# A change to a kernel

A Trainium2 kernel in Tile for eight cores. Each change is traced through the code before it is run; then its result is given, and at the end why.

## The inputs

From the reference program:

~~~python
kernel_name = 'mk_seq_preln_d1_jaxref_r4_77cb8c'
_drawn_inputs = setup_float32
def setup_float32(seed: int=0):
    np.random.seed(seed)
    _w = jnp.asarray
    def _L0_attn_setup():
        import jax, jax.numpy as jnp
        import numpy as np
        BLOCK = 64
        EPS = 1e-06
        def _silu(x):
            return x * jax.nn.sigmoid(x)
        key = jax.random.key(0)
        k1, k2, k3, k4 = jax.random.split(key, 4)
        embed_dim, hidden_dim = (512, 512)
        b, n, h = (2, 1024, 16)
        x = jax.random.normal(k1, (b, n, embed_dim), dtype=jnp.float32)
        slope_rate = jax.random.uniform(k2, (h, 1, 1), dtype=jnp.float32, minval=0.01, maxval=1.0)
        W_qkvu = jax.random.normal(k3, (4 * hidden_dim, embed_dim), dtype=jnp.float32) / np.sqrt(embed_dim)
        W_out = jax.random.normal(k4, (embed_dim, hidden_dim), dtype=jnp.float32) / np.sqrt(hidden_dim)
        return {'x': x, 'slope_rate': slope_rate, 'W_qkvu': W_qkvu, 'W_out': W_out}
    _L0_attn_in = _L0_attn_setup()
    def _L0_ffn_setup():
        import jax, jax.numpy as jnp
        import numpy as np
        HIDDEN = 512
        INTER = 1408
        B, S = (2, 512)
        def _ternary(key, shape):
            return jax.random.randint(key, shape, -1, 2).astype(jnp.float32)
        key = jax.random.key(0)
        ks = jax.random.split(key, 7)
        x = jax.random.normal(ks[0], (B, S, HIDDEN), dtype=jnp.float32)
        gate_w = _ternary(ks[1], (INTER, HIDDEN))
        up_w = _ternary(ks[2], (INTER, HIDDEN))
        down_w = _ternary(ks[3], (HIDDEN, INTER))
        gate_s = jax.random.uniform(ks[4], (INTER,), minval=0.01, maxval=0.1, dtype=jnp.float32)
        up_s = jax.random.uniform(ks[5], (INTER,), minval=0.01, maxval=0.1, dtype=jnp.float32)
        down_s = jax.random.uniform(ks[6], (HIDDEN,), minval=0.01, maxval=0.1, dtype=jnp.float32)
        return {'x': x, 'gate_w': gate_w, 'up_w': up_w, 'down_w': down_w, 'gate_s': gate_s, 'up_s': up_s, 'down_s': down_s}
    _L0_ffn_in = _L0_ffn_setup()
    _d = {'L0_attn_x': _L0_attn_in['x'], 'L0_attn_slope_rate': _L0_attn_in['slope_rate'], 'L0_attn_W_qkvu': _L0_attn_in['W_qkvu'], 'L0_attn_W_out': _L0_attn_in['W_out'], 'L0_ffn_gate_w': _L0_ffn_in['gate_w'], 'L0_ffn_up_w': _L0_ffn_in['up_w'], 'L0_ffn_down_w': _L0_ffn_in['down_w'], 'L0_ffn_gate_s': _L0_ffn_in['gate_s'], 'L0_ffn_up_s': _L0_ffn_in['up_s'], 'L0_ffn_down_s': _L0_ffn_in['down_s']}
    _x0 = _d['L0_attn_x']
    _d['L0_attn_x'] = jax.random.normal(jax.random.fold_in(jax.random.key(0), 1), (4, 1024, 512), dtype=_x0.dtype)
    del _x0
    return _d
def setup_float32(seed=0):
    import zlib
    import numpy as np
    out = dict(_drawn_inputs(seed))
    spreads = {}
    factors = {}
    for name, (base, spread) in spreads.items():
        noise = np.random.default_rng([zlib.crc32(name.encode()), seed]).standard_normal(out[name].shape)
        drawn = base * np.exp(spread * noise) if base else spread * noise
        out[name] = jnp.asarray(drawn.astype(out[name].dtype))
    for name, factor in factors.items():
        out[name] = (out[name] * factor).astype(out[name].dtype)
    return out
def setup_inputs():
    return {k: jnp.asarray(v).astype(jnp.bfloat16) for k, v in setup_float32(0).items()}
~~~

## The kernel

This version passes the check below.

~~~python
from contextlib import ExitStack
from concourse import bass, mybir
from concourse.libnrt import PhysicalAddress, logical_to_physical_core_id
from concourse.replica_groups import get_dma_mask_from_physical
BF = mybir.dt.bfloat16
F32 = mybir.dt.float32
ALU = mybir.AluOpType
ACT = mybir.ActivationFunctionType
POOL = mybir.EngineType.Pool
SP = mybir.EngineType.SP
ALL8 = ("core_a", "core_b", "hbm")
ARMS = 256
ENGINES = {mybir.EngineType.PE, mybir.EngineType.Activation, mybir.EngineType.DVE, POOL, SP}
def input_shard_spec():
    return {
        "L0_attn_x": (("core_a", "core_b"), "hbm", None),
        "L0_attn_W_out": (ALL8, None),
        "L0_ffn_gate_w": (None, ("core_b", "hbm")),
        "L0_ffn_up_w": (None, ("core_b", "hbm")),
        "L0_ffn_down_w": (ALL8, None),
        "L0_ffn_down_s": (ALL8,),
    }
def peer_of(arm, rank):
    logical = arm.logical - arm.logical % 8 + rank
    phys = logical_to_physical_core_id(logical, arm.node_id_4)
    return PhysicalAddress.from_phys(phys, arm.node_id_4)
def kernel(tc, ins, outs):
    nc = tc.nc
    out = outs[0]
    x_in = ins["L0_attn_x"]
    slope = ins["L0_attn_slope_rate"]
    wqkvu = ins["L0_attn_W_qkvu"]
    wout = ins["L0_attn_W_out"]
    gw, uw, dw = ins["L0_ffn_gate_w"], ins["L0_ffn_up_w"], ins["L0_ffn_down_w"]
    gs, us, ds_ = ins["L0_ffn_gate_s"], ins["L0_ffn_up_s"], ins["L0_ffn_down_s"]
    with ExitStack() as es:
        cp = es.enter_context(tc.sbuf_pool(name="const", bufs=1))
        wp = es.enter_context(tc.sbuf_pool(name="work", bufs=4))
        pool = es.enter_context(tc.psum_pool(name="ps", bufs=1))
        pp, sp, st = [0, 1, 2], [3, 4, 5, 6], [7]
        def ct(shape, dt, name, tag=None):
            return cp.tile(shape, dt, name=name, tag=tag or name)
        def ps(dt=F32, ring=pp):
            b = ring.pop(0)
            ring.append(b)
            return pool.tile([128, 512 if dt == F32 else 1024], dt, name="ps", tag=f"b{b}")
        ev1 = ct([128, 8, 768], BF, "ev1")
        ev2 = ct([128, 8, 1664], BF, "ev2")
        ev3 = ct([128, 8, 704], BF, "ev3")
        mine1 = ct([128, 768], BF, "mine1")
        mine2 = ct([128, 1664], BF, "mine2")
        mine3 = ct([128, 704], BF, "mine3")
        sin = ct([128, 128], BF, "sin")
        pieces = [(0, 0, 512), (1, 0, 512), (2, 0, 512), (3, 0, 256), (3, 256, 256)]
        gath = [ct([128, 8, n], BF, f"gath{i}") for i, (_, _, n) in enumerate(pieces)]
        nc.gpsimd.memset(sin[:], 0.0)
        cc = es.enter_context(
            tc.collective(
                replica_groups=[list(range(8))],
                shared_outs=[ev1[:], ev2[:], ev3[:], sin[:]] + [g[:] for g in gath],
                sems=5 + len(pieces),
            )
        )
        s_w1, s_w2, s_w3, s_st, s_l2, *s_g = cc.sems
        es.enter_context(tc.manual_schedule(engines=ENGINES))
        groups = "R p f -> S p R f"
        wz = ct([128, 512], BF, "wz")
        nc.vector.memset(wz[:], 0.0)
        pw = ps(ring=st)
        def warm_pe(n):
            for _ in range(n):
                nc.tensor.matmul(pw[:], lhsT=wz[:, 0:128], rhs=wz[:], start=True, stop=True)
        warm_pe(9)
        nhalf = ct([128, 1], F32, "nhalf")
        nc.vector.memset(nhalf[:], -0.5)
        ones = ct([128, 1], BF, "ones")
        nc.vector.memset(ones[:], 1.0)
        warm = ct([128, 1], F32, "warm")
        nc.scalar.activation(warm[:], nhalf[:], ACT.Exp)
        xs = ct([128, 4, 512], BF, "xs")
        xv = x_in[0].rearrange("(t p) f -> p t f", p=128)
        wk_n = ct([128, 4, 512], BF, "wk_n")
        wq_n = ct([128, 512], BF, "wq_n")
        kview = wqkvu[512:1024, :].rearrange("(m p) f -> p m f", p=128)
        slb = ct([128, 16], BF, "slb")
        fd = ct([16, 256], BF, "fd")
        mask = ct([128, 16, 128], BF, "mask")
        dtab = ct([128, 4, 130], BF, "dtab")
        vu = ct([128, 512], BF, "vu")
        wqs = ct([64, 512], BF, "wqs")
        nc.sync.dma_start(xs[:, 0, :], xv[:, 0, :])
        nc.sync.dma_start(
            slb[:], slope[:, :, :].rearrange("h a b -> (h a b)").partition_broadcast(128)
        )
        nc.sync.dma_start(xs[:, 1, :], xv[:, 1, :])
        nc.sync.dma_start(wk_n[:, 1:3, :], kview[:, 1:3, :])
        nc.sync.dma_start(xs[:, 2:4, :], xv[:, 2:4, :])
        for arm in tc.SwitchCoreId([SP], n=ARMS):
            r = arm.logical % 8
            nc.sync.dma_start(vu[:], wqkvu[1024 + r * 128 : 1152 + r * 128, :])
            for h in range(2):
                nc.sync.dma_start(
                    wqs[32 * h : 32 * h + 32, :],
                    wqkvu[384 * h : 384 * h + 256, :].rearrange("(g r i) f -> g r i f", g=2, r=8)[:, r, :, :])
        nc.sync.dma_start(wk_n[:, 3, :], kview[:, 3, :])
        ident = ct([128, 128], BF, "ident")
        nc.gpsimd.memset(ident[:], 0.0)
        nc.gpsimd.affine_select(
            out=ident[:], in_=ident[:], compare_op=ALU.not_equal, fill=1.0,
            base=0, pattern=[[-1, 128]], channel_multiplier=1,
        )
        dist = ct([16, 129], F32, "dist")
        nc.gpsimd.iota(dist[:], pattern=[[-1, 129]], base=128, channel_multiplier=0,
                       allow_small_or_imprecise_dtypes=True)
        nc.gpsimd.memset(fd[:, 129:256], 0.0)
        nslh = ct([16, 1], F32, "nslh")
        slsq = ct([16, 16], F32, "slsq")
        nc.vector.scalar_tensor_tensor(slsq[:], slb[0:16, :], -1.0, ident[0:16, 0:16],
                                       ALU.mult, ALU.mult, accum_out=nslh[:])
        nc.scalar.activation(fd[:, 0:129], dist[:], ACT.Exp, scale=nslh[:])
        fdd = tc.dram_tile([16, 256], BF, name="fdd")
        nc.sync.dma_start(fdd[:], fd[:])
        nc.sync.dma_start(wq_n[:], wqkvu[256:384, :])
        gu_n = ct([128, 11, 128], BF, "gu_n")
        wo_n = ct([64, 512], BF, "wo_n")
        nc.sync.dma_start(wo_n[:], wout[:, :])
        dw_n = ct([64, 1408], BF, "dw_n")
        gus = ct([22, 128], BF, "gus")
        dsc = ct([64, 1], BF, "dsc")
        def load_mask(g0, g1):
            src = fdd[:]
            nc.sync.dma_start(
                mask[:, 4 * g0 : 4 * g1, :],
                bass.AP(src.tensor, src.offset + 4 * g0 * 256 + 1,
                        [[1, 128], [256, 4 * (g1 - g0)], [1, 128]]))
        load_mask(2, 3)
        src = fdd[:]
        for j in range(4):
            nc.sync.dma_start(
                dtab[32 * j : 32 * j + 32, :, :],
                bass.AP(src.tensor, src.offset + j * 256, [[0, 32], [1024, 4], [1, 130]]))
        load_mask(1, 2)
        for arm in tc.SwitchCoreId([SP], n=ARMS):
            r = arm.logical % 8
            nc.sync.dma_start(gu_n[:], (gw if r < 4 else uw)[:, :].rearrange("(j p) f -> p j f", p=128))
        load_mask(3, 4)
        load_mask(0, 1)
        nc.sync.dma_start(dsc[:], ds_[:].unsqueeze(1))
        nc.sync.dma_start(dw_n[:], dw[:, :])
        nc.sync.dma_start(gus[0:11, :], gs[:].rearrange("(j p) -> j p", p=128))
        nc.sync.dma_start(gus[11:22, :], us[:].rearrange("(j p) -> j p", p=128))
        lamh = ct([128, 16], F32, "lamh")
        lam = ct([128, 4, 4], F32, "lam")
        base = ct([128, 16], F32, "base")
        nc.vector.memset(base[:], 0.36787944117144233)
        def chunk_decay():
            nc.gpsimd.tensor_scalar_mul(lamh[:], slb[:], 128.0)
            nc.gpsimd.tensor_tensor(lamh[:], base[:], lamh[:], ALU.pow)
            nc.gpsimd.memset(lam[:, 0, :], 1.0)
            for j in range(4):
                sl_ = slice(32 * j, 32 * j + 32)
                nc.gpsimd.tensor_copy(
                    lam[sl_, 1, :], lamh[:].rearrange("p (g j) -> p j g", j=4)[sl_, j, :])
            for c in (2, 3):
                nc.gpsimd.tensor_tensor(lam[:, c, :], lam[:, c - 1, :], lam[:, 1, :], ALU.mult)
        warm2 = ct([128, 1], F32, "warm2")
        nc.scalar.activation(warm2[:], nhalf[:], ACT.Silu)
        def evac(eng, dst, src):
            if eng == "v":
                nc.vector.tensor_copy(dst, src)
            else:
                nc.scalar.copy(dst, src)
        def transpose4(src, dst, eng, pool=None):
            p = ps(BF, pool or pp)
            for k in range(4):
                nc.tensor.transpose(
                    p[:, k * 128 : k * 128 + 128], src[:, k * 128 : k * 128 + 128], ident[:]
                )
            evac(eng, dst, p[:, 0:512].rearrange("p (k f) -> p k f", k=4))
        def ln_stats(src):
            bn = wp.tile([128, 1, 6], F32, name="bn", tag="bn")
            nc.vector.bn_stats(bn[:, 0, :], src)
            return ln_final(bn)
        def ln_final(bn):
            mv = wp.tile([128, 2], F32, name="mv", tag="mv")
            rs = wp.tile([128, 1], F32, name="rs", tag="rs")
            nc.vector.bn_aggr(mv[:], bn[:])
            nc.gpsimd.tensor_scalar_add(rs[:], mv[:, 1:2], 1e-5)
            nc.gpsimd.tensor_tensor(rs[:], rs[:], nhalf[:], ALU.pow)
            return mv, rs
        def ln_apply(src, mv, rs):
            xn = wp.tile([128, 512], BF, name="xn", tag="xn")
            nc.vector.tensor_scalar(xn[:], src, mv[:, 0:1], rs[:], ALU.subtract, ALU.mult)
            return xn
        xTh = [ct([128, 4, 256], BF, f"xT{h}") for h in range(2)]
        def xT(k, t0, t1):
            return xTh[t0 // 2][:, k, (t0 % 2) * 128 : (t0 % 2 + t1 - t0) * 128]
        def xT_dst(t):
            return xTh[t // 2][:, :, (t % 2) * 128 : (t % 2 + 1) * 128]
        wkT = ct([128, 4, 512], BF, "wkT")
        wqT = [ct([128, 4, 128], BF, f"wqT{g}") for g in range(4)]
        msl = [slice(m * 128, m * 128 + 128) for m in range(4)]
        def transk(m):
            transpose4(wk_n[:, m, :], wkT[:, :, msl[m]], "s", sp)
        s1 = [None] * 4
        s1[0] = ln_stats(xs[:, 0, :])
        s1[1] = ln_stats(xs[:, 1, :])
        xn0 = ln_apply(xs[:, 0, :], *s1[0])
        s1[2] = ln_stats(xs[:, 2, :])
        xn1 = ln_apply(xs[:, 1, :], *s1[1])
        s1[3] = ln_stats(xs[:, 3, :])
        transk(2)
        transpose4(xn0, xT_dst(0), "s")
        transk(1)
        pm = ps(BF)
        for k in range(4):
            nc.tensor.transpose(pm[:, msl[k]], vu[:, msl[k]], ident[:])
        transpose4(xn1, xT_dst(1), "v")
        xn2 = ln_apply(xs[:, 2, :], *s1[2])
        p = pm
        for k in range(4):
            nc.tensor.transpose(p[:, 512 + k * 64 : 576 + k * 64], wqs[:, msl[k]], ident[0:64, 0:64])
        nc.scalar.copy(mine1[:], p[:, 0:768])
        inc1 = cc.remote_dma_broadcast_einops(ev1[:], mine1[:], remote_sem=s_w1, repeat=groups)
        cc.wait_inc(s_w1, inc1, acquire=[ev1[:]])
        transpose4(wq_n, wqT[2][:], "s", sp)
        transk(3)
        xn3 = ln_apply(xs[:, 3, :], *s1[3])
        chunk_decay()
        kT = ct([128, 4, 512], BF, "kT")
        qT = ct([128, 4, 512], BF, "qT")
        qd = ct([128, 4, 512], BF, "qd")
        uT = [ct([128, 4, 256], BF, f"uT{h}") for h in range(2)]
        vN = ct([128, 4, 512], BF, "vN")
        kd = ct([128, 4, 512], BF, "kd")
        def wk_at(g, k):
            return wkT[:, k, msl[g]]
        def wq_at(g, k):
            return wqT[g][:, k, :]
        def gather(dst, n):
            nc.vector.tensor_copy(
                dst.rearrange("p k (r i) -> p r k i", r=8),
                ev1[:, :, 512:768].rearrange("p r (k g i) -> p r g k i", k=4, g=4)[:, :, n, :, :])
        def wq_gather(g):
            gather(wqT[g][:], {0: 0, 1: 1, 3: 2}[g])
        def proj_mm(p, w, g, t0, t1):
            for k in range(4):
                nc.tensor.matmul(p[:, t0 * 128 : t1 * 128], lhsT=w(g, k),
                                 rhs=xT(k, t0, t1), start=k == 0, stop=k == 3)
        def proj(w, dst, g):
            p = ps()
            proj_mm(p, w, g, 0, 2)
            proj_mm(p, w, g, 2, 4)
            nc.scalar.activation(dst[:, g, :], p[:], ACT.Silu)
        def qdecay(g, eng=nc.gpsimd):
            eng.tensor_tensor(
                qd[:, g, :].rearrange("p (c m) -> p c m", c=4),
                qT[:, g, :].rearrange("p (c m) -> p c m", c=4),
                dtab[:, g, 127::-1].unsqueeze(1).to_broadcast([128, 4, 128]), ALU.mult)
        gusT = ct([128, 22], F32, "gusT")
        dsf = ct([64, 1], F32, "dsf")
        dd = ct([64, 64], BF, "dd")
        def share_out():
            p = ps(ring=st)
            for k in range(4):
                nc.tensor.matmul(p[:, k * 64 : k * 64 + 64], lhsT=wo_n[:, msl[k]],
                                 rhs=ident[0:64, 0:64], start=True, stop=True)
            nc.scalar.copy(mine2[:, 1408:1664], p[:, 0:256])
        def share2():
            for j0, j1 in ((0, 6), (6, 11)):
                p = ps(BF)
                for j in range(j0, j1):
                    nc.tensor.transpose(p[:, (j - j0) * 128 : (j - j0) * 128 + 128],
                                        gu_n[:, j, :], ident[:])
                nc.scalar.copy(mine2[:, j0 * 128 : j1 * 128], p[:, 0 : (j1 - j0) * 128])
            inc2 = cc.remote_dma_broadcast_einops(ev2[:], mine2[:], remote_sem=s_w2, repeat=groups,
                                                  local_sem=s_l2)
            cc.wait_inc(s_w2, inc2, acquire=[ev2[:]])
        def ffn_scales():
            p = ps(BF)
            nc.tensor.transpose(p[:, 0:22], gus[:], ident[0:22, 0:22])
            nc.scalar.copy(gusT[:], p[:, 0:22])
        def share3():
            res = []
            for j0, j1 in ((0, 8), (8, 11)):
                p = ps()
                for j in range(j0, j1):
                    nc.tensor.matmul(p[:, (j - j0) * 64 : (j - j0) * 64 + 64],
                                     lhsT=dw_n[:, j * 128 : j * 128 + 128],
                                     rhs=dd[:], start=True, stop=True)
                res.append((p, j0, j1))
            return res
        def send3():
            inc3 = cc.remote_dma_broadcast_einops(ev3[:], mine3[:], remote_sem=s_w3, repeat=groups)
            cc.wait_inc(s_w3, inc3, acquire=[ev3[:]])
        P = [None] * 16
        def scores(g, mid=None):
            banks = [ps(ring=sp) for _ in range(4)]
            for c in range(4):
                for j in range(4):
                    sl_ = slice(32 * j, 32 * j + 32)
                    nc.tensor.matmul(banks[j][:, msl[c]], lhsT=kT[sl_, g, msl[c]],
                                     rhs=qT[sl_, g, msl[c]], start=True, stop=True)
            for j in range(4):
                pt = cp.tile([128, 4, 128], BF, name="P", tag=f"P{4 * g + j}")
                src = banks[j][:].rearrange("p (c m) -> p c m", c=4)
                if j == 3:
                    raw = wp.tile([128, 4, 128], BF, name="raw", tag="raw", bufs=4)
                    nc.scalar.copy(raw[:], src)
                    src = raw[:]
                nc.vector.tensor_tensor(
                    pt[:], src, mask[:, 4 * g + j, ::-1].unsqueeze(1).to_broadcast([128, 4, 128]),
                    ALU.mult)
                P[4 * g + j] = pt
                if mid and j == 1:
                    mid()
        def vproj(t):
            p = ps()
            for k in range(4):
                nc.tensor.matmul(p[:], lhsT=xT(k, t, t + 1), rhs=ev1[:, 0:4, msl[k]],
                                 start=k == 0, stop=k == 3)
            nc.scalar.copy(vN[:, t, :], p[:])
        kdT = ct([128, 4, 512], BF, "kdT")
        def kdecay(g):
            nc.gpsimd.tensor_tensor(
                kdT[:, g, :].rearrange("p (c m) -> p c m", c=4),
                kT[:, g, :].rearrange("p (c m) -> p c m", c=4),
                dtab[:, g, 1:129].unsqueeze(1).to_broadcast([128, 4, 128]), ALU.mult)
        def ktrans(t, ring=pp):
            p = ps(BF, ring)
            for i in range(2):
                for g in range(4):
                    nc.tensor.transpose(p[:, i * 512 + g * 128 : i * 512 + g * 128 + 128],
                                        kdT[:, g, msl[t + i]], ident[:])
            nc.scalar.copy(kd[:, t : t + 2, :], p[:].rearrange("p (t f) -> p t f", t=2))
        pk0, pq0, pk1 = ps(), ps(), ps()
        proj_mm(pk0, wk_at, 2, 0, 2)
        transpose4(xn2, xT_dst(2), "v", sp)
        proj_mm(pk1, wk_at, 1, 0, 2)
        transpose4(xn3, xT_dst(3), "v", sp)
        proj_mm(pq0, wq_at, 2, 0, 2)
        proj_mm(pk0, wk_at, 2, 2, 4)
        nc.scalar.activation(kT[:, 2, :], pk0[:], ACT.Silu)
        proj_mm(pq0, wq_at, 2, 2, 4)
        nc.scalar.activation(qT[:, 2, :], pq0[:], ACT.Silu)
        proj_mm(pk1, wk_at, 1, 2, 4)
        nc.scalar.activation(kT[:, 1, :], pk1[:], ACT.Silu)
        del pk0, pq0, pk1
        L = ct([128, 4, 128], F32, "L")
        fs = ct([128, 128], BF, "fs")
        tmp = ct([128, 128], F32, "tmp")
        def b3(a):
            return a.rearrange("p (g e) -> p g e", g=4)
        pa = None
        def states(c):
            for g in range(4):
                for j in range(4):
                    h = 4 * g + j
                    nc.tensor.matmul(
                        pa[32 * j : 32 * j + 32, c * 128 + g * 32 : c * 128 + g * 32 + 32],
                        lhsT=kd[:, c, h * 32 : h * 32 + 32], rhs=vN[:, c, h * 32 : h * 32 + 32],
                        start=True, stop=True)
        lam1 = lam[:, 1, :].unsqueeze(2).to_broadcast([128, 4, 32])
        def chain_mul(c):
            nc.vector.tensor_tensor(b3(tmp[:]), b3(L[:, c, :]), lam1, ALU.mult)
        def chain(c):
            if c == 0:
                nc.vector.tensor_copy(L[:, 1, :], pa[:, msl[0]])
            else:
                dst = L[:, c + 1, :] if c < 3 else fs[:]
                nc.vector.tensor_tensor(dst, tmp[:], pa[:, msl[c]], ALU.add)
            if c < 3:
                chain_mul(c + 1)
        def uproj(half, g):
            p = ps()
            for k in range(4):
                nc.tensor.matmul(p[:, 0:256], lhsT=ev1[:, 4 + g, msl[k]], rhs=xTh[half][:, k, :],
                                 start=k == 0, stop=k == 3)
            nc.scalar.mul(uT[half][:, g, :], p[:, 0:256], 512.0 ** 0.5)
        kdecay(2)
        kdecay(1)
        share_out()
        scores(2, lambda: wq_gather(1))
        proj(wk_at, kT, 3)
        kdecay(3)
        vproj(0)
        proj(wq_at, qT, 1)
        gather(wkT[:, :, 0:128], 3)
        wq_gather(3)
        wq_gather(0)
        proj(wk_at, kT, 0)
        kdecay(0)
        scores(1)
        proj(wq_at, qT, 3)
        share2()
        qdecay(2)
        qdecay(1)
        ktrans(0, st)
        pa = ps(ring=st)
        vproj(1)
        scores(3)
        qdecay(3)
        states(0)
        chain(0)
        ktrans(2)
        nc.gpsimd.tensor_copy(dsf[:], dsc[:])
        nc.gpsimd.tensor_scalar_mul(dd[:], ident[0:64, 0:64], dsf[:, 0:1])
        vproj(2)
        vproj(3)
        states(1)
        states(2)
        chain(1)
        chain(2)
        proj(wq_at, qT, 0)
        uproj(0, 0)
        states(3)
        chain(3)
        for arm in tc.SwitchCoreId([POOL], n=ARMS):
            r = arm.logical % 8
            if r % 2 == 0:
                to = peer_of(arm, r + 1)
                cc.remote_dma(sin[:], fs[:], remote_sem=s_st, pid=to.pnc, routing_id=to.rid,
                              dma_engine_mask=get_dma_mask_from_physical(arm.pa.phys, to.phys))
            else:
                cc.wait_inc(s_st, 16, acquire=[sin[:]])
        cc.wait_inc(s_l2, nc.gpsimd.remote_dma_broadcast_local_sem_inc,
                    acquire_for_writing=[mine2[:]], block_collective=True)
        qdecay(0, nc.vector)
        scores(0)
        for g in range(1, 4):
            uproj(0, g)
        uproj(1, 0)
        S = ct([128, 4, 128], F32, "S")
        Sb = ct([128, 4, 128], BF, "Sb")
        def scaled_state():
          nc.vector.tensor_tensor(
            S[:, 1:4, :].rearrange("p c (g e) -> p c g e", g=4),
            b3(sin[:]).unsqueeze(1).to_broadcast([128, 3, 4, 32]),
            lam[:, 1:4, :].unsqueeze(3).to_broadcast([128, 3, 4, 32]), ALU.mult)
        def total_state():
          nc.vector.tensor_tensor(Sb[:, 1:4, :], S[:, 1:4, :], L[:, 1:4, :], ALU.add)
        def part(t, c0, n):
            return t[:].rearrange("p a b -> p (a b)")[:, c0 * 512 : c0 * 512 + n * 4].rearrange(
                "p (a b) -> p a b", a=4)
        uo = [part(wk_n, c, 128) for c in range(4)]
        osq = [mask[:, 4 * c : 4 * c + 4, :] for c in range(4)]
        x1 = ct([128, 4, 512], F32, "x1")
        x2T = [part(wkT, t, 128) for t in range(4)]
        p0a, p0b = ps(ring=sp), ps(ring=st)
        po = [None] + [ps(ring=sp) for _ in range(3)]
        def po_at(c, g):
            if c:
                return po[c][:, msl[g]]
            return (p0a if g < 2 else p0b)[:, msl[g % 2]]
        def av(c):
            for g in range(4):
                for j in range(4):
                    h = 4 * g + j
                    nc.tensor.matmul(po_at(c, g)[32 * j : 32 * j + 32],
                                     lhsT=vN[:, c, h * 32 : h * 32 + 32], rhs=P[h][:, c, :],
                                     start=g == 0 or (c == 0 and g == 2), stop=False)
        def inter(c):
            for g in range(4):
                for j in range(4):
                    sl_ = slice(32 * j, 32 * j + 32)
                    nc.tensor.matmul(po_at(c, g)[sl_],
                                     lhsT=(Sb[:, c, :] if c else sin[:])[sl_, g * 32 : g * 32 + 32], rhs=qd[sl_, g, msl[c]],
                                     start=False, stop=g == 3 or (c == 0 and g == 1),
                                     tile_position=(32 * j, 32 * j))
        def halves(c):
            if c:
                return [(slice(0, 4), po[c][:].rearrange("p (g m) -> p g m", g=4))]
            return [(slice(0, 2), p0a[:, 0:256].rearrange("p (g m) -> p g m", g=2)),
                    (slice(2, 4), p0b[:, 0:256].rearrange("p (g m) -> p g m", g=2))]
        def square(c, h=0):
            gs_, pv = halves(c)[h]
            nc.scalar.activation(osq[c][:, gs_, :], pv, ACT.Square)
        def gated(c, h=0):
            gs_, pv = halves(c)[h]
            nc.vector.tensor_tensor(uo[c][:, gs_, :], pv, uT[c // 2][:, gs_, msl[c % 2]], ALU.mult)
        rmss = [None] * 4
        def rms(t):
            pr = ps()
            for g in range(4):
                nc.tensor.matmul(pr[:, 0:1], lhsT=osq[t][:, g, :], rhs=ones[:],
                                 start=g == 0, stop=g == 3)
            r = wp.tile([128, 1], F32, name="rms", tag="rms")
            nc.vector.tensor_scalar_add(r[:], pr[:, 0:1], 512e-6)
            nc.gpsimd.tensor_tensor(r[:], r[:], nhalf[:], ALU.pow)
            rmss[t] = r
        lnd = [None] * 4
        def outproj(t, c0=0, n=512, pool=None):
            p = ps(ring=pool or pp)
            for g in range(4):
                a = 1408 + g * 64
                nc.tensor.matmul(p[:, 0:n], lhsT=uo[t][:, g, :],
                                 rhs=ev2[:, c0 // 64 : (c0 + n) // 64, a : a + 64],
                                 start=g == 0, stop=g == 3)
            return p
        def resid(t, p, c0=0, n=512):
            nc.vector.scalar_tensor_tensor(x1[:, t, c0 : c0 + n], p[:, 0:n], rmss[t][:],
                                           xs[:, t, c0 : c0 + n], ALU.mult, ALU.add)
        def stats2(t):
            lnd[t] = ln_stats(x1[:, t, :])
        def ln2(t):
            lnd[t] = ln_apply(x1[:, t, :], *lnd[t])
        def ln2_act(t):
            mv, rs = lnd[t]
            xn = wp.tile([128, 512], BF, name="xn", tag="xn")
            nb = wp.tile([128, 1], F32, name="nb", tag="nb")
            nc.gpsimd.tensor_tensor(nb[:], mv[:, 0:1], rs[:], ALU.mult)
            nc.gpsimd.tensor_scalar_mul(nb[:], nb[:], -1.0)
            nc.scalar.activation(xn[:], x1[:, t, :], ACT.Identity, bias=nb[:], scale=rs[:])
            lnd[t] = xn
        def trans2(t):
            transpose4(lnd[t], x2T[t], "s")
        av(0)
        av(1)
        scaled_state()
        inter(0)
        gated(0, 0)
        square(0, 1)
        gated(0, 1)
        square(0, 0)
        total_state()
        uproj(1, 1)
        ffn_scales()
        rms(0)
        q0a = outproj(0, 0, 256, st)
        q0b = outproj(0, 256, 256)
        inter(1)
        square(1)
        av(2)
        inter(2)
        square(2)
        av(3)
        inter(3)
        square(3)
        bn0 = wp.tile([128, 2, 6], F32, name="bn0", tag="bn0")
        resid(0, q0a, 0, 256)
        nc.vector.bn_stats(bn0[:, 0, :], x1[:, 0, 0:256])
        resid(0, q0b, 256, 256)
        nc.vector.bn_stats(bn0[:, 1, :], x1[:, 0, 256:512])
        lnd[0] = ln_final(bn0)
        gated(1)
        uproj(1, 2)
        uproj(1, 3)
        shares = share3()
        ln2(0)
        rms(1)
        gated(2)
        transpose4(lnd[0], x2T[0], "s", st)
        p1a = outproj(1, 0, 256, sp)
        p1b = outproj(1, 256, 256, sp)
        gated(3)
        for p, j0, j1 in shares:
            nc.scalar.copy(mine3[:, j0 * 64 : j1 * 64], p[:, 0 : (j1 - j0) * 64])
        send3()
        sp.insert(2, 7)
        hd = [ct([128, 11, 128], BF, f"hd{t}") for t in range(4)]
        def gate_up(t, j):
            p = ps(ring=pp if t == 0 and j in (3, 4) else sp)
            for w in range(2):
                for k in range(4):
                    nc.tensor.matmul(p[:, msl[w]],
                                     lhsT=ev2[:, 4 * w + k, j * 128 : j * 128 + 128],
                                     rhs=x2T[t][:, k, :], start=k == 0, stop=k == 3)
            sg = wp.tile([128, 128], BF, name="sg", tag="sg")
            nc.scalar.activation(sg[:], p[:, 0:128], ACT.Silu, scale=gusT[:, j : j + 1])
            nc.vector.scalar_tensor_tensor(hd[t][:, j, :], p[:, 128:256], gusT[:, 11 + j : 12 + j],
                                           sg[:], ALU.mult, ALU.mult)
        pend = {}
        ov = out[:, :, :].rearrange("b (h t p) f -> p t (b h) f", h=2, t=4)
        def down(i):
            t, c0, n = pieces[i]
            p = ps()
            for j in range(11):
                nc.tensor.matmul(p[:, 0:n], lhsT=hd[t][:, j, :],
                                 rhs=ev3[:, c0 // 64 : (c0 + n) // 64, j * 64 : j * 64 + 64],
                                 start=j == 0, stop=j == 10)
                if t < 3 and j == 6:
                    trans2(t + 1)
            y = wp.tile([128, n], BF, name="y", tag=f"y{i}", bufs=1)
            nc.vector.tensor_tensor(y[:], p[:, 0:n], x1[:, t, c0 : c0 + n], ALU.add)
            for arm in tc.SwitchCoreId([POOL, SP], n=ARMS):
                r = arm.logical % 8
                to = peer_of(arm, 0)
                if r != 0:
                    cc.remote_dma(gath[i][:, r, :], y[:], remote_sem=s_g[i], pid=to.pnc,
                                  routing_id=to.rid,
                                  dma_engine_mask=get_dma_mask_from_physical(arm.pa.phys, to.phys))
                else:
                    n_in = 0
                    for q in range(1, 8):
                        n_in += bin(get_dma_mask_from_physical(
                            peer_of(arm, q).phys, arm.pa.phys)).count("1")
                    cc.wait_inc(s_g[i], n_in, acquire=[gath[i][:]])
                    nc.sync.dma_start(ov[:, t, 0, c0 : c0 + n], y[:])
                    nc.sync.dma_start(ov[:, t, 1:8, c0 : c0 + n], gath[i][:, 1:8, :])
        for t in range(4):
            for j in range(11):
                gate_up(t, j)
                n = t + 1
                if 0 < t < 3 and j == 0:
                    rms(n)
                elif 0 < t < 3 and j == 1:
                    pend[n] = outproj(n)
                elif t == 0 and j == 1:
                    resid(1, p1a, 0, 256)
                elif t == 0 and j == 2:
                    resid(1, p1b, 256, 256)
                elif 0 < t < 3 and j == 2:
                    resid(n, pend.pop(n))
                elif t < 3 and j == (4 if t else 3):
                    stats2(n)
                elif t < 3 and j == 8:
                    ln2_act(n)
            down(t)
        down(4)
~~~

## The check

Each version is built for the chip and then run in the instruction-level simulator with its race detector on. The run must end, and the outputs must be finite and agree with the reference within bounds. A version can fail by a data race, a semaphore race, a deadlock, NaN or inf, wrong values, a read of memory that it has not written, or a refusal by the build. The simulator fills memory that was never written with NaN and refuses most reads of bytes that still belong to an earlier tile. Tile gives a tile its slot at its first write; tiles of one tag take their slots in the order in which the code first writes them, while other ready work may be reordered; a deadlock over slots is found when the kernel is built.

## Change 1, to the kernel above

~~~diff
--- before.py
+++ after.py
@@ -102,7 +102,6 @@
                 nc.sync.dma_start(
                     wqs[32 * h : 32 * h + 32, :],
                     wqkvu[384 * h : 384 * h + 256, :].rearrange("(g r i) f -> g r i f", g=2, r=8)[:, r, :, :])
-        nc.sync.dma_start(wk_n[:, 3, :], kview[:, 3, :])
         ident = ct([128, 128], BF, "ident")
         nc.gpsimd.memset(ident[:], 0.0)
         nc.gpsimd.affine_select(
@@ -120,6 +119,7 @@
         nc.scalar.activation(fd[:, 0:129], dist[:], ACT.Exp, scale=nslh[:])
         fdd = tc.dram_tile([16, 256], BF, name="fdd")
         nc.sync.dma_start(fdd[:], fd[:])
+        nc.sync.dma_start(wk_n[:, 3, :], kview[:, 3, :])
         nc.sync.dma_start(wq_n[:], wqkvu[256:384, :])
         gu_n = ct([128, 11, 128], BF, "gu_n")
         wo_n = ct([64, 512], BF, "wo_n")
@@ -261,7 +261,7 @@
         dsf = ct([64, 1], F32, "dsf")
         dd = ct([64, 64], BF, "dd")
         def share_out():
-            p = ps(ring=st)
+            p = ps()
             for k in range(4):
                 nc.tensor.matmul(p[:, k * 64 : k * 64 + 64], lhsT=wo_n[:, msl[k]],
                                  rhs=ident[0:64, 0:64], start=True, stop=True)
@@ -339,6 +339,8 @@
         proj_mm(pk1, wk_at, 1, 0, 2)
         transpose4(xn3, xT_dst(3), "v", sp)
         proj_mm(pq0, wq_at, 2, 0, 2)
+        pk3 = ps(ring=st)
+        proj_mm(pk3, wk_at, 3, 0, 2)
         proj_mm(pk0, wk_at, 2, 2, 4)
         nc.scalar.activation(kT[:, 2, :], pk0[:], ACT.Silu)
         proj_mm(pq0, wq_at, 2, 2, 4)
@@ -381,7 +383,9 @@
         kdecay(1)
         share_out()
         scores(2, lambda: wq_gather(1))
-        proj(wk_at, kT, 3)
+        proj_mm(pk3, wk_at, 3, 2, 4)
+        nc.scalar.activation(kT[:, 3, :], pk3[:], ACT.Silu)
+        del pk3
         kdecay(3)
         vproj(0)
         proj(wq_at, qT, 1)
~~~

### Trace

1. Hunks in order.
   - Hunks 1 and 2 move `nc.sync.dma_start(wk_n[:, 3, :], kview[:, 3, :])` from before `ident` to after `nc.sync.dma_start(fdd[:], fd[:])`; it stays on the SP queue.
   - Hunk 3: `share_out` takes `ps()` (ring `pp`, banks 0 to 2) where it took `st` (bank 7).
   - Hunk 4: `pk3 = ps(ring=st)`, tag b7, and four matmuls into columns 0:256.
   - Hunk 5: `proj(wk_at, kT, 3)` becomes the second half into `pk3`, the Silu into `kT[:, 3, :]`, and `del pk3`.

2. Moved load: can SP block on something that needs it? `fdd` waits for `fd`. That comes from the ACT Exp over `dist` (Pool) with `nslh` (DVE, from `slb` and `ident`), and from the Pool memset of `fd[:, 129:256]`. Ahead of them are memsets, `affine_select`, `iota` and the first warm activation. `slb` is the second SP load. None reads `wk_n`, so the wait ends without the moved load.

3. Does any reader of row 3 now precede its writer? The reader is `transk(3)`, traced much later; it still follows the DMA in the code, so the read-after-write edge exists. `uo = part(wk_n, c, 128)` reuses those bytes only in the later `gated` calls. PE stands at `transk(3)` until the load lands. The `mine1` path lies before it: `vu` and `wqs` are loaded earlier, and its transposes and ACT copy precede `transk(3)`. No core's first broadcast waits on the moved load.

4. Ring `pp`, by hand: `transpose4(xn0)` b0, `pm` b1, `transpose4(xn1)` b2, then `pk0` b0, `pq0` b1, `pk1` b2. `share_out` now pops b0, and the removed `proj` no longer does. `vproj(0)` is still b1, `proj(wq_at, qT, 1)` b2, `proj(wk_at, kT, 0)` b0. The count of pops is unchanged, so later pairings keep their banks.
   - Is b0 free at `share_out`? The last use of `pk0` is the Silu into `kT[:, 2, :]`, traced ahead of it. Its inputs, both token halves, are also ahead on PE. Reuse waits for that ACT read, which needs nothing from `share_out`.
   - `share_out` fills columns 0:256 and its copy reads exactly 0:256. Each matmul there is a complete group, so clearing the other groups' bits loses no sum.

5. Ring `st`: `pw` b7, `pk3` b7, `ktrans(0, st)` b7, then `pa` b7. `pw` has only the nine warm matmuls, all early on PE. Does `pk3`, held longer than the old `share_out` tile, meet another b7 tile? Between its first write and its Silu come `share_out` (b0) and `scores(2)` (b5, b6, b3, b4). `ktrans(0, st)` follows the Silu by a long way, and `sp.insert(2, 7)` is later still. The slot is free in code order.

6. Operands of the first half: `wk_at(3, k)` is `wkT[:, k, msl[3]]`, columns 384:512, from `transk(3)`. `xT(k, 0, 2)` is `xTh[0][:, k, 0:256]`, from `transpose4(xn0)` and `transpose4(xn1)`. All precede the new call. Second half: `xT(k, 2, 4)` is `xTh[1][:, k, 0:256]`, from `xn2` and `xn3`, also earlier. `gather(wkT[:, :, 0:128], 3)` touches only columns 0:128, and comes after.

7. Does the split accumulation lose data? The first group runs k = 0 to 3 with start at 0 on columns 0:256, closed by k = 3. The second starts on 256:512 after `scores(2)`. The Trainium skill's PSUM page says `first_mm` clears bits over the bank, not data; the first half needs no further add, so its data stands. Both halves cover 512 columns before the Silu reads them. The matmuls between go to other banks.

8. Could holding `pk3` over `scores(2)` close a cycle? `scores(2)` waits for its masks, for sp banks and, on DVE, for `ev1` through `wq_gather(1)`. `mine1` was sent long before, by every core, without `pk3`. After that, PE needs only `xTh[1]` and `wkT`, already formed, then ACT runs the Silu. `kdecay(3)` and `scores(3)` follow that write. No wait points backward.

9. Collisions on bank 7: the only non-PE access to `pk3` is the Silu, tied to its eight matmuls; the next PE write there is `ktrans`, after release. `share_out`'s ACT copy of b0 is likewise tied to PE. `del pk3` follows its last use, and no nested function names it. The operands keep the shapes and engines of the old `proj`.

10. Nothing found fails. The riskiest access is the long-held `pk3` in bank 7. It is closed by `nc.scalar.activation(kT[:, 3, :], pk3[:], ACT.Silu)` standing ahead of `ktrans(0, st)`. The forecast is a pass.

Verdict before the run: it passes the check (chance of passing: 95 in 100).

### Result

The version passed the check.

## Why change 1 passed

A near version deadlocked:

~~~text
concourse.bass_interp.DeadlockException: Deadlock detected!
Tile ps_1384 (needed by I-1385, InstMatmult from kernel.py::266) is waiting for a slot of tag 'b7' of pool 'ps' (bufs=1); all of that tag's slots are held by ps_1359.
If the tiles on a line above must be live at the same time, raise bufs= for their tag or give some of them another tag.
Core 0, ins I-1386, InstMatmult from kernel.py::266 deadlocked waiting for instruction I-1385, InstMatmult from kernel.py::266 to start in instruction I-1386
Core 0, ins I-1387, InstMatmult from kernel.py::266 deadlocked waiting for instruction I-1385, InstMatmult from kernel.py::266 to start in instruction I-1387
[cut]
~~~

From that version to this one:

~~~diff
--- before.py
+++ after.py
@@ -262,5 +262,5 @@
         dd = ct([64, 64], BF, "dd")
         def share_out():
-            p = ps(ring=st)
+            p = ps()
             for k in range(4):
                 nc.tensor.matmul(p[:, k * 64 : k * 64 + 64], lhsT=wo_n[:, msl[k]],
~~~

Where it could most easily break is bank 7. `st` holds only 7, and the pool has `bufs=1`, so one tile owns tag b7. `pk3 = ps(ring=st)` takes that slot at its first matmuls and keeps it until the Silu after `proj_mm(pk3, wk_at, 3, 2, 4)`. Between those points the code runs `share_out()` and `scores(2, ...)`.

In the near version `share_out` also drew from `st`. Its first matmul needed b7 while the holder's remaining matmuls stood behind it on PE, so neither could advance. The message reports the wait: `ps_1384`, needed by I-1385, waits for a slot of tag b7 held by `ps_1359`. It prints no variable names, but it places I-1385 at line 266, which by the hunk header above is the matmul in `share_out`. So `ps_1384` is that function's tile, and `ps_1359` is `pk3`, the only b7 tile begun and unfinished at that point of the code. That the holder's remaining matmuls stand behind is read from the code.

`p = ps()` moves that tile to b0, whose earlier tile `pk0` ends with `nc.scalar.activation(kT[:, 2, :], pk0[:], ACT.Silu)`, ahead of `share_out` in the code. `scores(2)` uses b5, b6, b3 and b4. The next b7 tile, in `ktrans(0, st)`, comes after the Silu of `pk3`.

The deciding rule comes from the code and the message: a tag with one slot cannot serve a second tile before the first tile's last use.

The trace in hindsight. The forecast was right. Step 5 decided it, with step 4: the b7 tiles up to `pa` are `pw`, `pk3`, the `ktrans` tile and `pa`, and `share_out` has moved to b0. A recount agrees: `pp` gives b0, b1, b2, b0, b1, b2, then b0 to `share_out`; `sp` stands at b5 when `scores(2)` begins. The pass settles, for the build and the simulator, the doubts about the moved load, the slot order and the accumulation in two halves. A chip run of this version is not run.

To carry over. When a PSUM tile is kept open across other calls, check that no call between its first write and its last read draws from the same one-slot tag.
